# A change to a kernel

A Trainium2 kernel in raw Bass. Each change is traced through the code before it is run; then its result is given, and at the end why.

## The inputs

From the reference program:

~~~python
kernel_name = 'mk_flamingo_gated_d1_seqx_r8_e0e1d5'
~~~

The reference program's inputs, by name, type and shape:

~~~text
x: float32 [32, 64, 512]
ctx_4096: float32 [32, 64, 512]
g_xattn: float32 [1]
g_ffn: float32 [1]
L0_xattn_Wq: float32 [512, 512]
L0_xattn_bq: float32 [512]
L0_xattn_Wk: float32 [512, 512]
L0_xattn_bk: float32 [512]
L0_ffn_W_gate: float32 [512, 8]
L0_ffn_b_gate: float32 [8]
L0_ffn_W_e: float32 [8, 512, 512]
L0_ffn_b_e: float32 [8, 512]
~~~

## The kernel

This version passes the check below. Parts that the changes do not touch are left out, as marked.

~~~python
import concourse.bass as bass
from concourse import mybir
from contextlib import ExitStack
fp32 = mybir.dt.float32
fp32r = mybir.dt.float32r
fp16 = mybir.dt.float16
bf16 = mybir.dt.bfloat16
i32 = mybir.dt.int32
u32 = mybir.dt.uint32
ALU = mybir.AluOpType
ACT = mybir.ActivationFunctionType
AX = mybir.AxisListType
ds = bass.ds
P = 128
B, S, D = 32, 64, 512
E, TOPK = 8, 2
KC = D // P
N = B * S
TJ = 2
GT = TJ * P
GROUPS = N // GT
TILES = N // P
XR = 4
BLOCKS = (TOPK * N - E) // P + E
BU = 4
TURNS = (BLOCKS - 1) // BU
BW = BLOCKS + BLOCKS % 2
PIECES = E * KC
GP = PIECES // GROUPS
SCALE = float(D) ** -0.5
EPS = 1e-5
assert GROUPS % 2 == 0 and GP % 2 == 0 and BLOCKS > TURNS * BU
def gated_xattn_moe(nc, x, ctx_, g_x, g_f, Wq, bq, Wk, bk, Wg, bg, We, be, out):
# ... lines 34 to 37 left out
    h_dram = nc.dram_tensor("h_dram", [N, D], fp32, kind="Internal").ap()
    h_v = h_dram.rearrange("(g j p) d -> p g j d", j=TJ, p=P)
    ctx = ExitStack()
    with ctx:
        def sb_in(stack, name, shape, dt):
            return stack.enter_context(nc.sbuf_tensor(name, shape, dt))
        def sem(name):
            return ctx.enter_context(nc.semaphore(name))
        def sb(name, shape, dt):
            return sb_in(ctx, name, shape, dt)
        we_hi = sb("we_hi", [P, E * KC, D], fp32r)
        we_lo = sb("we_lo", [P, E * KC, D], fp32r)
        ident = sb("ident", [P, P], fp32)
        earlier = sb("earlier", [P, P], bf16)
# ... lines 52 to 58 stand in the diff
        half_neg = sb("half_neg", [P, TJ], fp32)
# ... lines 60 to 70 stand in the diff
        gate = sb("gate", [1, 1], fp32)
        add_at = sb("add_at", [P, BU], u32)
        expert_of = sb("expert_of", [1, BW], i32)
        s1 = ExitStack()
        x_sb = sb_in(s1, "x_sb", [P, XR, TJ, D], fp32)
        s0 = ExitStack()
# ... lines 77 to 83 stand in the diff
        gT = sb_in(s1, "gT", [P, KC, GT], fp32)
        cT = sb_in(s1, "cT", [P, TJ, KC, P], fp32)
        hT = sb_in(s1, "hT", [P, TJ, KC, P], fp32)
        c_sb = sb_in(s1, "c_sb", [P, 2, TJ, D], fp32)
        m_hi = sb_in(s1, "m_hi", [P, KC, D], fp32r)
        m_lo = sb_in(s1, "m_lo", [P, KC, D], fp32r)
        a_sb = sb_in(s1, "a_sb", [P, TJ, D], fp32)
        h_sb = sb_in(s1, "h_sb", [P, TJ, D], fp32)
        w_raw = sb_in(s1, "w_raw", [P, 2, D], fp32)
# ... lines 93 to 103 stand in the diff
        neg_peak = sb_in(s1, "neg_peak", [P, TJ], fp32)
        exp_sum = sb_in(s1, "exp_sum", [P, TJ], fp32)
        exp_inv = sb_in(s1, "exp_inv", [P, TJ], fp32)
        att_gain = sb_in(s1, "att_gain", [P, TJ], fp32)
        st1 = sb_in(s1, "st1", [P, TJ, 6], fp32)
        mv1 = sb_in(s1, "mv1", [P, TJ, 2], fp32)
        ve1 = sb_in(s1, "ve1", [P, TJ], fp32)
        rstd1 = sb_in(s1, "rstd1", [P, TJ], fp32)
        st2 = sb_in(s1, "st2", [P, TJ, 6], fp32)
        mv2 = sb_in(s1, "mv2", [P, TJ, 2], fp32)
        ve2 = sb_in(s1, "ve2", [P, TJ], fp32)
        rstd2 = sb_in(s1, "rstd2", [P, TJ], fp32)
        logit = sb_in(s1, "logit", [P, TJ, E], fp32)
        best = sb_in(s1, "best", [P, TJ, E], fp32)
        best_at = sb_in(s1, "best_at", [P, TJ, E], u32)
        best_f = sb_in(s1, "best_f", [P, TJ, TOPK], fp32)
        mask = sb_in(s1, "mask", [P, TJ, E], bf16)
        s1.close()
        s2 = ExitStack()
        be_sb = sb_in(s2, "be_sb", [P, E, D], fp32)
        in_slot = sb_in(s2, "in_slot", [P, TOPK * TILES, P], fp16)
        in_blk = sb_in(s2, "in_blk", [P, TOPK * TILES, BW], fp16)
        prod = sb_in(s2, "prod", [P, TILES, E], fp32)
        rank_of = sb_in(s2, "rank_of", [P, TOPK, TILES], fp32)
        first_of = sb_in(s2, "first_of", [P, TOPK, TILES], fp32)
        rank_i = sb_in(s2, "rank_i", [P, TOPK, TILES], i32)
        slot_i = sb_in(s2, "slot_i", [P, TOPK, TILES], i32)
        blk_i = sb_in(s2, "blk_i", [P, TOPK, TILES], i32)
        rank_blk = sb_in(s2, "rank_blk", [P, TOPK, TILES], fp32)
        count_i = sb_in(s2, "count_i", [P, E], i32)
        nblk_i = sb_in(s2, "nblk_i", [P, E], i32)
        nblk = sb_in(s2, "nblk", [P, E], fp32)
        blk_end = sb_in(s2, "blk_end", [P, E], fp32)
        blk_first = sb_in(s2, "blk_first", [P, E], fp32)
# ... lines 138 to 163 stand in the diff
        x_first = [sem(f"x_first{g}") for g in range(3)]
# ... lines 165 to 173 stand in the diff
        g_done = sem("g_done"); g_evac = sem("g_evac")
        scores_done = sem("scores_done"); peak_done = sem("peak_done"); neg_done = sem("neg_done")
        exp_done = sem("exp_done"); inv_done = sem("inv_done"); att_gain_done = sem("att_gain_done")
# ... lines 177 to 184 stand in the diff
        row_in = [sem(f"row_in{u}") for u in range(BU)]
        xT_done = sem("xT_done"); xT_hi_done = sem("xT_hi_done"); xT_lo_done = sem("xT_lo_done")
        y_done = sem("y_done"); y_biased = sem("y_biased"); y_ready = sem("y_ready"); added = sem("added")
        gather_known = sem("gather_known"); add_known = sem("add_known")
        block = ctx.enter_context(nc.Block())
        @block.sync
        def _(sp):
            sp.dma_start(wq_sb[:, :, :], Wq.rearrange("(p k) x -> p k x", p=P)).then_inc(proj_in, 16)
            sp.dma_start(wk_sb[:, :, :], Wk.rearrange("(p k) x -> p k x", p=P)).then_inc(proj_in, 16)
            sp.dma_start(x_sb[:, 0], x_v[:, 0]).then_inc(x_first[0], 16)
            sp.dma_start(bqk[:, 0, :], bq.rearrange("(p k) -> p k", p=P)).then_inc(bias_in, 16)
            sp.dma_start(bqk[:, 1, :], bk.rearrange("(p k) -> p k", p=P)).then_inc(bias_in, 16)
            sp.dma_start(x_sb[:, 1], x_v[:, 1]).then_inc(x_first[1], 16)
            sp.dma_start(c_sb[:, 0], c_v[:, 0]).then_inc(c_first, 16)
            sp.dma_start(gates[:, 0:1], g_x[None, :].to_broadcast([P, 1])).then_inc(small_in, 16)
            sp.dma_start(gates[:, 1:2], g_f[None, :].to_broadcast([P, 1])).then_inc(small_in, 16)
            sp.dma_start(bg_sb[:, :], bg[None, :].to_broadcast([P, E])).then_inc(small_in, 16)
            sp.dma_start(wg_sb[:, :, :], Wg.rearrange("(k p) e -> p k e", p=P)).then_inc(small_in, 16)
# ... lines 203 to 217 stand in the diff
                sp.wait_ge(pv_done, TJ * g + TJ)
# ... lines 219 to 241 stand in the diff
        @block.scalar
        def _(act):
            def load_w(n, buf):
                act.dma_start(w_raw[:, buf:buf + 1, :], we_v[:, ds(n, 1), :]).then_inc(w_in[buf], 16)
            def piece_hi(g, q, more):
                n = GP * g + q
                if more and (q or not isinstance(g, int) or g):
                    act.wait_ge(w_lo_done, n)
                    load_w(n + 1, (q + 1) % 2)
                act.wait_ge(w_in[q % 2], 16 * (GP // 2 * g + q // 2 + 1))
                nc.scalar.copy(we_hi[:, ds(n, 1), :], w_raw[:, q % 2:q % 2 + 1, :]).then_inc(w_hi_done, 1)
            load_w(0, 0)
            load_w(1, 1)
            act.wait_ge(small_in, 64)
            nc.scalar.activation(tanh_g[:, :], gates[:, :], ACT.Tanh).then_inc(tanh_done, 1)
            for c in range(KC):
                act.wait_ge(m_done, c + 1)
# ... lines 259 to 285 stand in the diff
                        e = nc.scalar.activation(p_sb[rr, j, r0:r0 + S], s_sb[rr, j], ACT.Exp,
# ... lines 287 to 303 stand in the diff
            group(GROUPS - 1, False, True)
            evac_h(GROUPS - 1)
            def block_hi(b, u):
                act.wait_ge(xT_done, b + 1)
                nc.scalar.copy(xT_hi[:, u], tbv[u]).then_inc(xT_hi_done, 1)
            with act.Fori(0, TURNS) as i:
                for u in range(BU):
                    block_hi(i * BU + u, u)
            for b in range(TURNS * BU, BLOCKS):
                block_hi(b, b % BU)
        @block.vector
        def _(dve):
# ... lines 316 to 319 left out
            nc.vector.memset(p_sb[:, :, :], 0.0).then_inc(const_done, 1)
            nc.vector.memset(ones8[:, :], 1.0)
            nc.vector.memset(taken[:, :], 0.0).then_inc(mask_step, 1)
            def stats1(q, g):
                for j in range(TJ):
                    nc.vector.bn_stats(st1[:, j], x_sb[:, ds(g % XR, 1), j]).then_inc(st1_step, 1)
                dve.drain()
                for j in range(TJ):
                    nc.vector.bn_aggr(mv1[:, j], st1[:, j]).then_inc(st1_step, 1)
                dve.wait_ge(st1_step, 5 * q + 4)
                nc.vector.tensor_scalar(ve1[:, :], mv1[:, :, 1], EPS, None, ALU.add).then_inc(st1_step, 1)
            def norm1(q, g, first):
                dve.wait_ge(rstd1_done, q + 1)
                for j in range(TJ):
                    if not first:
                        dve.wait_ge(aT_done, TJ * (q - 1) + j + 1)
                    nc.vector.tensor_scalar(a_sb[:, j], x_sb[:, ds(g % XR, 1), j], mv1[:, j, 0:1],
                                            rstd1[:, j:j + 1], ALU.subtract, ALU.mult).then_inc(a_ready, 1)
# ... lines 338 to 389 stand in the diff
                                            ALU.add, ALU.max, accum_out=peak[rr, j:j + 1]).then_inc(peak_done, 1)
# ... lines 391 to 438 stand in the diff
                    norm1(g + 2, g + 2, False)
# ... lines 440 to 457 stand in the diff
                    nc.vector.bn_stats(st2[:, j], x_sb[:, ds(g % XR, 1), j]).then_inc(st2_step, 1)
                dve.drain()
                for j in range(TJ):
# ... lines 461 to 483 stand in the diff
                if c:
                    after(2)
                nc.vector.tensor_tensor(prod[:, :, :], rank[:, :, :], chosen[:, c], ALU.mult).then_inc(route_step, 1)
                after(2 * c + 1)
                nc.vector.tensor_reduce(rank_of[:, c], prod[:, :, :], AX.X, ALU.add).then_inc(route_step, 1)
            after(4)
            nc.vector.tensor_copy(rank_i[:, :, :], rank_of[:, :, :]).then_inc(route_step, 1)
            after(5)
# ... lines 492 to 496 left out
            nc.vector.tensor_copy(slot_of[:, :, :], slot_i[:, :, :]).then_inc(route_step, 1)
            nc.vector.tensor_copy(rank_blk[:, :, :], blk_i[:, :, :]).then_inc(route_step, 1)
            dve.wait_ge(count_done, 1)
            nc.vector.tensor_scalar(count_i[:, :], cnt_ps, float(P - 1), None, ALU.add).then_inc(route_step, 1)
# ... lines 501 to 506 left out
            nc.vector.tensor_tensor_scan(blk_end[:, :], ones8[:, :], nblk[:, :], 0.0, ALU.mult,
                                         ALU.add).then_inc(route_step, 1)
            after(13)
            nc.vector.tensor_tensor(blk_first[:, :], blk_end[:, :], nblk[:, :], ALU.subtract).then_inc(route_step, 1)
            for c in range(TOPK):
                after(14 + 2 * c)
                nc.vector.tensor_tensor(prod[:, :, :], chosen[:, c], blk_first[:, None, :].to_broadcast([P, TILES, E]),
                                        ALU.mult).then_inc(route_step, 1)
                after(15 + 2 * c)
                nc.vector.tensor_reduce(first_of[:, c], prod[:, :, :], AX.X, ALU.add).then_inc(route_step, 1)
            after(18)
            nc.vector.tensor_tensor(blk_of[:, :, :], rank_blk[:, :, :], first_of[:, :, :],
                                    ALU.add).then_inc(route_step, 1)
            after(19)
            for c in range(TOPK):
                for t in range(TILES):
                    n = c * TILES + t
                    nc.vector.tensor_scalar(in_slot[:, n], iota_p[:, :], slot_of[:, c, t:t + 1], None,
                                            ALU.is_equal).then_inc(slot_hot, 1)
                    nc.vector.tensor_scalar(in_blk[:, n], iota_blk[:, :], blk_of[:, c, t:t + 1],
                                            token1[:, t:t + 1], ALU.is_equal, ALU.mult).then_inc(blk_hot, 1)
            nc.vector.tensor_tensor(past[:, :, :], iota_blk[0:1, :, None].to_broadcast([1, BW, E]),
                                    blk_end[0:1, None, :].to_broadcast([1, BW, E]), ALU.is_ge).then_inc(route_step, 1)
            after(20)
            nc.vector.tensor_reduce(n_past[:, :], past[:, :, :], AX.X, ALU.add).then_inc(route_step, 1)
# ... lines 532 to 535 left out
            nc.vector.tensor_scalar(gather_row[:, :], table_ps, -1.0, 0.0, ALU.add, ALU.max).then_inc(rows_known, 1)
            nc.vector.tensor_scalar(pad_at[:, :], table_ps, 0.0, pad_row[:, 0:1], ALU.is_equal,
                                    ALU.mult).then_inc(route_step, 1)
            after(22)
            nc.vector.scalar_tensor_tensor(add_row[:, :], table_ps, -1.0, pad_at[:, :], ALU.add,
                                           ALU.add).then_inc(rows_known, 1)
# ... lines 542 to 544 left out
            def block_lo(b, u):
                dve.wait_ge(xT_hi_done, b + 1)
                nc.vector.tensor_tensor(xT_lo[:, u], tbv[u], xT_hi[:, u].bitcast(fp32),
                                        ALU.subtract).then_inc(xT_lo_done, 1)
            def block_y(b, u, first):
                e = dve.value_load(expert_of[0:1, ds(b, 1)], min_val=0, max_val=E - 1)
                dve.wait_ge(y_done, b + 1)
                nc.vector.tensor_tensor(y_raw[:, u], yb[u][:, :], be_sb[:, ds(e, 1), :], ALU.add).then_inc(y_biased, 1)
# ... lines 553 to 555 left out
                nc.vector.tensor_scalar(y_sb[:, u], y_raw[:, u], 0.0, ffn_gain[:, 0:1], ALU.max,
                                        ALU.mult).then_inc(y_ready, 1)
# ... lines 558 to 570 left out
        def _(pool):
            def piece_lo(g, q):
                n = GP * g + q
                pool.wait_ge(w_hi_done, n + 1)
                nc.gpsimd.tensor_tensor(we_lo[:, ds(n, 1), :], w_raw[:, q % 2:q % 2 + 1, :],
                                        we_hi[:, ds(n, 1), :].bitcast(fp32), ALU.subtract).then_inc(w_lo_done, 1)
            def rstd(q, steps, var_eps, rstd_, done):
                pool.wait_ge(steps, 5 * q + 5)
                nc.gpsimd.tensor_tensor(rstd_[:, :], var_eps[:, :], half_neg[:, :], ALU.pow).then_inc(done, 1)
# ... lines 580 to 597 left out
            def group(g, ahead):
                if ahead:
                    rstd(g + 2, st1_step, ve1, rstd1, rstd1_done)
                for q in range(GP):
                    piece_lo(g, q)
                rstd(g, st2_step, ve2, rstd2, rstd2_done)
# ... lines 604 to 611 left out
            def add(b, u):
                pool.indirect_dma_start(out=out, out_offset=bass.IndirectOffsetOnAxis(ap=add_at[:, u:u + 1], axis=0),
                                        in_=y_sb[:, u, :], in_offset=None, compute_op=ALU.add).then_inc(added, 16)
# ... lines 615 to 618 left out
            pool.wait_ge(h_stored, 16 * GROUPS)
# ... lines 620 to 622 left out
            pool.wait_ge(x1_stored, 16 * GROUPS)
            pool.wait_ge(pad_stored, 16)
            def turn(b, u, first, more):
                v = (u + 1) % BU
                nc.gpsimd.tensor_copy(add_at[:, u:u + 1], add_row[:, ds(b, 1)]).then_inc(add_known, 1)
                if more:
                    pool.wait_ge(xT_done, b + 2)
                    nc.gpsimd.tensor_copy(gather_at[:, v:v + 1], gather_row[:, ds(b + BU + 1, 1)]).then_inc(gather_known, 1)
# ... lines 631 to 633 left out
                if not first:
                    pool.wait_ge(added, 16 * b)
                nc.gpsimd.tensor_tensor(gate[:, :], gate[:, :], gate[:, :], ALU.add)
                add(b, u)
# ... lines 638 to 645 left out
            with pool.Fori(1, TURNS - 1) as i:
# ... lines 647 to 652 left out
        def _(pe):
            def chunks4(dst, src, done, lane):
                for k in range(KC):
                    t = nc.tensor.transpose(dst[:, k * P:(k + 1) * P], src(k), ident[:, :])
                t.then_inc(done, 1)
            def product3(dst, k3, k_hi, k_lo, rhs_hi, rhs_lo):
                for k in range(k3):
                    nc.tensor.matmul(dst, k_hi(k), rhs_hi(k), start=(k == 0), stop=False)
                    nc.tensor.matmul(dst, k_hi(k), rhs_lo(k), start=False, stop=False)
                    last = nc.tensor.matmul(dst, k_lo(k), rhs_hi(k), start=False, stop=(k == k3 - 1))
                return last
            pe.wait_ge(proj_in, 32)
            for c in range(KC):
                for k in range(KC):
                    m = nc.tensor.matmul(m_ps[c][:, :], wq_sb[:, k, c * P:(c + 1) * P], wk_sb[:, k, :],
# ... lines 668 to 785 stand in the diff
                pe.wait_ge(blk_hot, n + 1)
                m = nc.tensor.matmul(table_ps, in_slot[:, n], in_blk[:, n], start=(n == 0), stop=(n == TOPK * TILES - 1))
            m.then_inc(table_done, 1)
            def transpose_rows(b, u, arrived):
                pe.wait_ge(row_in[u], arrived)
                chunks4(tb[u], lambda k: rows[:, u, k * P:(k + 1) * P], xT_done, u)
            def block_product(b, u, first):
                e = pe.value_load(expert_of[0:1, ds(b, 1)], min_val=0, max_val=E - 1)
                pe.wait_ge(xT_lo_done, b + 1)
                if not first:
                    pe.wait_ge(y_biased, b - BU + 1)
                product3(yb[u][:, :], KC, lambda k: xT_hi[:, u, k, :], lambda k: xT_lo[:, u, k, :],
                         lambda k: we_hi[:, ds(e * KC + k, 1), :], lambda k: we_lo[:, ds(e * KC + k, 1), :]).then_inc(y_done, 1)
# ... lines 799 to 804 left out
            with pe.Fori(1, TURNS) as i:
# ... lines 806 to 829 left out
~~~

## The check

Each version is built for the chip and then run in the instruction-level simulator with its race detector on. The run must end, and the outputs must be finite and agree with the reference within bounds. A version can fail by a data race, a semaphore race, a deadlock, NaN or inf, wrong values, a read of memory that it has not written, or a refusal by the build. The simulator fills memory that was never written with NaN and refuses most reads of bytes that still belong to an earlier tile. The race detector takes semaphore waits and drains, with what follows from them, as order. Queue order serves between TensorE's matmuls and transposes, except in the row-tile case below; on another engine it does not order a compute instruction's write after an earlier compute instruction's read, whatever the distance. It also counts as data races, when nothing orders them, two engines on one PSUM bank and 32-partition quadrant, reads included; two matmuls from different row tiles of one tiling mode into one bank and quadrant; and two Pool instructions in which different Q7 cores both read or both write the same 16 partitions, the cores being counted from each operand's start partition. A wait on an engine's compute instruction covers its earlier compute instructions. Most reads of SBUF or PSUM bytes last written under another tensor's name are refused, padding included.

## Change 1, to the kernel above

~~~diff
--- before.py
+++ after.py
@@ -52,7 +52,7 @@
         ones_b = sb("ones_b", [P, P], bf16)
         ones8 = sb("ones8", [P, E], fp32)
         iota_e = sb("iota_e", [P, E], fp32)
-        iota_p = sb("iota_p", [P, P], fp32)
+        iota_p = sb("iota_p", [P, P], fp16)
         iota_blk = sb("iota_blk", [P, BW], fp32)
         token1 = sb("token1", [P, TILES], fp32)
         pad_row = sb("pad_row", [P, 1], fp32)
@@ -60,11 +60,9 @@
         gates = sb("gates", [P, 2], fp32)
         tanh_g = sb("tanh_g", [P, 2], fp32)
         ffn_gain = sb("ffn_gain", [P, 1], fp32)
-        chosen = sb("chosen", [P, TOPK, TILES, E], fp32)
+        chosen = sb("chosen", [P, TOPK, TILES, E], bf16)
         rank = sb("rank", [P, TILES, E], fp32)
         taken = sb("taken", [P, E], bf16)
-        slot_of = sb("slot_of", [P, TOPK, TILES], fp32)
-        blk_of = sb("blk_of", [P, TOPK, TILES], fp32)
         gather_row = sb("gather_row", [P, BW], u32)
         add_row = sb("add_row", [P, BW], u32)
         gather_at = sb("gather_at", [P, BU], u32)
@@ -77,7 +75,7 @@
         wq_sb = sb_in(s0, "wq_sb", [P, KC, D], fp32)
         wk_sb = sb_in(s0, "wk_sb", [P, KC, D], fp32)
         bqk = sb_in(s0, "bqk", [P, 2, KC], fp32)
-        bq_rows = sb_in(s0, "bq_rows", [P, KC, P], fp32)
+        bk_rows = sb_in(s0, "bk_rows", [P, KC, P], fp32)
         s0.close()
         aT_hi = sb_in(s1, "aT_hi", [P, KC, GT], fp32r)
         aT_lo = sb_in(s1, "aT_lo", [P, KC, GT], fp32r)
@@ -93,11 +91,10 @@
         wg_sb = sb_in(s1, "wg_sb", [P, KC, E], fp32)
         bg_sb = sb_in(s1, "bg_sb", [P, E], fp32)
         w_vec = sb_in(s1, "w_vec", [P, KC], fp32)
-        u_vec = sb_in(s1, "u_vec", [P, KC, 2], fp32r)
+        u_rows = sb_in(s1, "u_rows", [P, D], fp32)
         bb = sb_in(s1, "bb", [P, 1], fp32)
         s_sb = sb_in(s1, "s_sb", [P, TJ, S], fp32)
         p_sb = sb_in(s1, "p_sb", [P, TJ, P], fp32)
-        pT_sb = sb_in(s1, "pT_sb", [P, TJ, P], fp32)
         row_sum = sb_in(s1, "row_sum", [P, TJ], fp32)
         row_term = sb_in(s1, "row_term", [P, TJ], fp32)
         peak = sb_in(s1, "peak", [P, TJ], fp32)
@@ -138,26 +135,27 @@
         past = sb_in(s2, "past", [1, BW, E], fp32)
         n_past = sb_in(s2, "n_past", [1, BW], fp32)
         pad_at = sb_in(s2, "pad_at", [P, BW], fp32)
+        slot_of = sb_in(s2, "slot_of", [P, TOPK, TILES], fp32)
+        blk_of = sb_in(s2, "blk_of", [P, TOPK, TILES], fp32)
         rows = sb_in(s2, "rows", [P, BU, D], fp32)
         xT_hi = sb_in(s2, "xT_hi", [P, BU, KC, P], fp32r)
         xT_lo = sb_in(s2, "xT_lo", [P, BU, KC, P], fp32r)
         y_raw = sb_in(s2, "y_raw", [P, BU, D], fp32)
         y_sb = sb_in(s2, "y_sb", [P, BU, D], fp32)
         s2.close()
-        tp = [ctx.enter_context(nc.psum_tensor(f"tp{i}", [P, D], fp32)) for i in range(2)]
+        tp = [ctx.enter_context(nc.psum_tensor(f"tp{i}", [P, D], fp32)) for i in range(3)]
         gb = [ctx.enter_context(nc.psum_tensor(f"gb{i}", [P, D], fp32)) for i in range(2)]
         sc = [ctx.enter_context(nc.psum_tensor(f"sc{i}", [P, D], fp32)) for i in range(2)]
-        pvb = ctx.enter_context(nc.psum_tensor("pvb", [P, D], fp32))
         mb = ctx.enter_context(nc.psum_tensor("mb", [P, D], fp32))
         m_ps = [gb[0], gb[1], sc[0], sc[1]]
-        w_ps, u_ps, bb_ps = mb[:, 0:KC], mb[:, KC:2 * KC], mb[:, 2 * KC:2 * KC + 1]
-        r_ps = mb[:, 16:16 + 2 * TJ].rearrange("p (j c) -> p j c", c=2)
+        w_ps, bb_ps, u_ps = mb[:, 0:KC], mb[:, KC:KC + 1], tp[2]
         l_ps = mb[:, 32:32 + TJ * E].rearrange("p (j e) -> p j e", e=E)
         rk_ps = mb[:, 64:64 + TJ * E].rearrange("p (j e) -> p j e", e=E)
         cnt_ps = mb[:, 96:96 + E]
-        table_ps = pvb[:, 0:BW]
-        tb = [tp[0], tp[1], mb, pvb]
+        table_ps = sc[0][:, 0:BW]
+        tb = [tp[0], tp[1], tp[2], mb]
         yb = [gb[0], gb[1], sc[0], sc[1]]
+        c_tp, a_tp, h_tp = (0, 1), (2, 0), (1, 2)
         tpv = [t[:, :].rearrange("p (k t) -> p k t", k=KC) for t in tp]
         tbv = [t[:, :].rearrange("p (k t) -> p k t", k=KC) for t in tb]
         proj_in = sem("proj_in"); bias_in = sem("bias_in"); small_in = sem("small_in")
@@ -165,9 +163,9 @@
         x_in = sem("x_in"); c_first = sem("c_first"); c_in = sem("c_in"); w_in = [sem(f"w_in{k}") for k in range(2)]; be_in = sem("be_in")
         x1_stored = sem("x1_stored"); h_stored = sem("h_stored"); pad_stored = sem("pad_stored")
         filled = sem("filled"); const_done = sem("const_done"); tanh_done = sem("tanh_done"); gain_done = sem("gain_done")
-        bq_spread = sem("bq_spread")
+        bk_spread = sem("bk_spread")
         m_done = sem("m_done"); vec_done = sem("vec_done"); m_hi_done = sem("m_hi_done"); m_lo_done = sem("m_lo_done")
-        vec_evac = sem("vec_evac"); u_hi_done = sem("u_hi_done")
+        vec_evac = sem("vec_evac")
         st1_step = sem("st1_step"); rstd1_done = sem("rstd1_done"); a_ready = sem("a_ready")
         aT_done = sem("aT_done"); aT_hi_done = sem("aT_hi_done"); aT_lo_done = sem("aT_lo_done")
         cT_done = sem("cT_done"); cT_evac = sem("cT_evac")
@@ -177,8 +175,8 @@
         pt_done = sem("pt_done"); pt_evac = sem("pt_evac"); pv_done = sem("pv_done"); x1_ready = sem("x1_ready")
         st2_step = sem("st2_step"); rstd2_done = sem("rstd2_done"); h_ready = sem("h_ready")
         hT_done = sem("hT_done"); hT_evac = sem("hT_evac"); logits_done = sem("logits_done"); mask_step = sem("mask_step")
-        mask_ready = sem("mask_ready"); misc_done = sem("misc_done"); row_summed = sem("row_summed")
-        misc_read = sem("misc_read")
+        mask_ready = sem("mask_ready"); ranks_done = sem("ranks_done"); row_summed = sem("row_summed")
+        ranks_read = sem("ranks_read"); terms_done = sem("terms_done"); logits_read = sem("logits_read")
         w_hi_done = sem("w_hi_done"); w_lo_done = sem("w_lo_done")
         count_done = sem("count_done"); route_step = sem("route_step"); slot_hot = sem("slot_hot"); blk_hot = sem("blk_hot")
         table_done = sem("table_done"); rows_known = sem("rows_known"); expert_known = sem("expert_known")
@@ -203,15 +201,16 @@
             sp.dma_start(x_sb[:, 2], x_v[:, 2]).then_inc(x_first[2], 16)
             sp.dma_start(c_sb[:, 1], c_v[:, 1]).then_inc(c_in, 16)
             sp.dma_start(x_sb[:, 3], x_v[:, 3]).then_inc(x_in, 16)
-            def store(g, first):
+            def store_x1(g):
                 sp.wait_ge(x1_ready, TJ * g + TJ)
                 sp.dma_start(out_v[:, ds(g, 1)], x_sb[:, ds(g % XR, 1)]).then_inc(x1_stored, 16)
+            def store_h(g, first):
                 sp.wait_ge(h_ready, TJ * g + TJ)
                 if not first:
                     sp.wait_ge(h_stored, 16 * g)
                 sp.dma_start(h_v[:, ds(g, 1)], h_sb[:, None]).then_inc(h_stored, 16)
+            def load_x(g):
                 sp.wait_ge(x1_stored, 16 * g + 16)
-            def load_x(g):
                 sp.wait_ge(x_in, 16 * g + 16)
                 sp.dma_start(x_sb[:, ds(g % XR, 1)], x_v[:, ds(g + XR, 1)]).then_inc(x_in, 16)
             def load_c(g, parity):
@@ -219,23 +218,23 @@
                 sp.wait_ge(c_in, 16 * g + 16)
                 sp.dma_start(c_sb[:, parity:parity + 1], c_v[:, ds(g + 2, 1)]).then_inc(c_in, 16)
             sp.dma_start(out[N:N + P, :], x.rearrange("b s d -> (b s) d")[0:P, :]).then_inc(pad_stored, 16)
-            store(0, True)
-            sp.wait_ge(pad_stored, 16)
-            load_c(0, 0)
-            load_x(0)
-            store(1, False)
-            load_c(1, 1)
-            load_x(1)
+            def group(g, parity, first):
+                store_x1(g)
+                load_c(g, parity)
+                load_x(g)
+                store_h(g, first)
+            group(0, 0, True)
+            group(1, 1, False)
             with sp.Fori(1, GROUPS // 2 - 2) as i:
                 for parity in range(2):
-                    g = 2 * i + parity
-                    store(g, False)
-                    load_c(g, parity)
-                    load_x(g)
+                    group(2 * i + parity, parity, False)
+            sp.wait_ge(pad_stored, 16)
             for g in range(GROUPS - XR, GROUPS):
-                store(g, False)
+                sp.wait_ge(x1_stored, 16 * g)
+                store_x1(g)
                 if g + 2 < GROUPS:
                     load_c(g, g % 2)
+                store_h(g, False)
             sp.wait_ge(h_ready, TILES)
             sp.dma_start(be_sb[:, :, :], be[None, :, :].to_broadcast([P, E, D])).then_inc(be_in, 16)
             sp.wait_ge(added, 16 * BLOCKS)
@@ -259,27 +258,26 @@
                 nc.scalar.copy(m_hi[:, c], m_ps[c][:, :]).then_inc(m_hi_done, 1)
             def evac_a(g, j):
                 act.wait_ge(aT_done, TJ * g + j + 1)
-                nc.scalar.copy(aT_hi[:, :, j * P:(j + 1) * P], tpv[j]).then_inc(aT_hi_done, 1)
-            def evac_g(g, pieces):
-                for c in range(KC):
-                    if pieces and c % 2 == 0:
-                        piece_hi(g - 1, 2 + c // 2, True)
-                    act.wait_ge(g_done, KC * g + c + 1)
-                    nc.scalar.activation(gT[:, c], gb[c % 2][:, 0:GT], ACT.Identity,
-                                         bias=w_vec[:, c:c + 1]).then_inc(g_evac, 1)
+                nc.scalar.copy(aT_hi[:, :, j * P:(j + 1) * P], tpv[a_tp[j]]).then_inc(aT_hi_done, 1)
+            def evac_g(g, c):
+                act.wait_ge(g_done, KC * g + c + 1)
+                nc.scalar.activation(gT[:, c], gb[c % 2][:, 0:GT], ACT.Identity,
+                                     bias=w_vec[:, c:c + 1]).then_inc(g_evac, 1)
             for j in range(TJ):
                 evac_a(0, j)
             act.wait_ge(vec_evac, 1)
-            evac_g(0, False)
+            for c in range(KC):
+                evac_g(0, c)
             act.wait_ge(const_done, 1)
             def group(g, first, last):
                 for j in range(TJ):
                     act.wait_ge(cT_done, TJ * g + j + 1)
-                    nc.scalar.copy(cT[:, j], tpv[j]).then_inc(cT_evac, 1)
-                for j in range(TJ):
-                    if not last:
+                    nc.scalar.copy(cT[:, j], tpv[c_tp[j]]).then_inc(cT_evac, 1)
+                if not last:
+                    for j in range(TJ):
                         evac_a(g + 1, j)
-                    piece_hi(g, j, True)
+                piece_hi(g, 0, True)
+                for j in range(TJ):
                     act.wait_ge(neg_done, TJ * g + j + 1)
                     for r0 in (0, S):
                         rr = slice(r0, r0 + S)
@@ -287,17 +285,21 @@
                                                  bias=neg_peak[rr, j:j + 1], scale=SCALE,
                                                  accum_out=exp_sum[rr, j:j + 1])
                     e.then_inc(exp_done, 1)
+                piece_hi(g, 1, True)
+                if not last:
+                    evac_g(g + 1, 0)
+                    evac_g(g + 1, 1)
                 if not first:
                     evac_h(g - 1)
+                piece_hi(g, 2, True)
                 if not last:
-                    evac_g(g + 1, True)
-                else:
-                    piece_hi(g, 2, True)
-                    piece_hi(g, 3, False)
+                    evac_g(g + 1, 2)
+                    evac_g(g + 1, 3)
+                piece_hi(g, 3, not last)
             def evac_h(g):
                 for j in range(TJ):
                     act.wait_ge(hT_done, TJ * g + j + 1)
-                    nc.scalar.copy(hT[:, j], tpv[j]).then_inc(hT_evac, 1)
+                    nc.scalar.copy(hT[:, j], tpv[h_tp[j]]).then_inc(hT_evac, 1)
             group(0, True, False)
             with act.Fori(1, GROUPS - 1) as g:
                 group(g, False, False)
@@ -338,52 +340,47 @@
             def lo_a(g, j):
                 dve.wait_ge(aT_hi_done, TJ * g + j + 1)
                 t = slice(j * P, (j + 1) * P)
-                nc.vector.tensor_tensor(aT_lo[:, :, t], tpv[j], aT_hi[:, :, t].bitcast(fp32),
+                nc.vector.tensor_tensor(aT_lo[:, :, t], tpv[a_tp[j]], aT_hi[:, :, t].bitcast(fp32),
                                         ALU.subtract).then_inc(aT_lo_done, 1)
-            def read_misc(g, ranks, rows_):
-                dve.wait_ge(misc_done, g + 1)
-                last = None
-                if ranks:
-                    last = nc.vector.tensor_copy(rank[:, ds(TJ * (g - 2), TJ), :], rk_ps)
-                if rows_:
-                    if last is not None:
-                        last.then_inc(row_summed, 1)
-                    nc.vector.tensor_reduce(row_sum[:, :], r_ps, AX.X, ALU.add).then_inc(misc_read, 1)
-                    dve.wait_ge(misc_read, g + 1)
-                    nc.vector.tensor_scalar(row_term[:, :], row_sum[:, :], bb[:, 0:1], None,
-                                            ALU.add).then_inc(row_summed, 1)
+            def row_terms(g, first):
+                if first:
+                    dve.wait_ge(a_ready, TJ)
                 else:
-                    last.then_inc(misc_read, 1)
+                    dve.drain()
+                for j in range(TJ):
+                    nc.vector.scalar_tensor_tensor(a_sb[:, j], a_sb[:, j], 1.0, u_rows[:, :], ALU.mult, ALU.mult,
+                                                   accum_out=row_sum[:, j:j + 1]).then_inc(row_summed, 1)
+                dve.wait_ge(row_summed, TJ * g + TJ)
+                nc.vector.tensor_scalar(row_term[:, :], row_sum[:, :], bb[:, 0:1], None, ALU.add).then_inc(terms_done, 1)
+            def read_ranks(g):
+                dve.wait_ge(ranks_done, g + 1)
+                nc.vector.tensor_copy(rank[:, ds(TJ * g, TJ), :], rk_ps).then_inc(ranks_read, 1)
             dve.wait_ge(x_first[0], 16)
             stats1(0, 0)
             norm1(0, 0, True)
             dve.wait_ge(bias_in, 32)
-            nc.vector.tensor_copy(bq_rows[:, :, :], bqk[:, 0, :, None].to_broadcast([P, KC, P])).then_inc(bq_spread, 1)
+            nc.vector.tensor_copy(bk_rows[:, :, :], bqk[:, 1, :, None].to_broadcast([P, KC, P])).then_inc(bk_spread, 1)
             for c in range(KC):
                 dve.wait_ge(m_hi_done, c + 1)
                 nc.vector.tensor_tensor(m_lo[:, c], m_ps[c][:, :], m_hi[:, c].bitcast(fp32),
                                         ALU.subtract).then_inc(m_lo_done, 1)
             dve.wait_ge(vec_done, 1)
-            nc.vector.tensor_copy(u_vec[:, :, 0:1], u_ps[:, :, None]).then_inc(u_hi_done, 1)
             nc.vector.tensor_copy(bb[:, :], bb_ps)
-            nc.vector.tensor_copy(w_vec[:, :], w_ps)
-            dve.wait_ge(u_hi_done, 1)
-            nc.vector.tensor_tensor(u_vec[:, :, 1:2], u_ps[:, :, None], u_vec[:, :, 0:1].bitcast(fp32),
-                                    ALU.subtract).then_inc(vec_evac, 1)
+            nc.vector.tensor_copy(u_rows[:, :], u_ps[:, :])
+            nc.vector.tensor_copy(w_vec[:, :], w_ps).then_inc(vec_evac, 1)
             for j in range(TJ):
                 lo_a(0, j)
             dve.wait_ge(x_first[1], 16)
             stats1(1, 1)
+            dve.wait_ge(vec_evac, 1)
+            row_terms(0, True)
             norm1(1, 1, False)
             dve.wait_ge(tanh_done, 1)
             nc.vector.tensor_scalar(ffn_gain[:, :], tanh_g[:, 1:2], 1.0 / TOPK, None, ALU.mult).then_inc(gain_done, 1)
-            read_misc(0, False, True)
-            def row_terms_in(g, first):
-                return 1 if first else 2 * g
-            def soft(g, j, first):
+            def soft(g, j):
                 dve.wait_ge(scores_done, TJ * g + j + 1)
                 if j == 0:
-                    dve.wait_ge(row_summed, 1 if first else 2 * g)
+                    dve.wait_ge(terms_done, g + 1)
                 for r0 in (0, S):
                     rr = slice(r0, r0 + S)
                     nc.vector.tensor_scalar(s_sb[rr, j], sc[j][rr, r0:r0 + S], row_term[rr, j:j + 1], None,
@@ -391,48 +388,58 @@
                 dve.wait_ge(peak_done, 2 * (TJ * g + j + 1))
                 nc.vector.tensor_scalar(neg_peak[:, j:j + 1], peak[:, j:j + 1], -SCALE, None,
                                         ALU.mult).then_inc(neg_done, 1)
-            MS = 10
+            MS = 9
             def masks(g):
                 b0 = MS * g + 1
                 dve.wait_ge(logits_done, g + 1)
                 nc.vector.tensor_tensor(logit[:, :, :], l_ps, bg_sb[:, None, :].to_broadcast([P, TJ, E]),
-                                        ALU.add).then_inc(mask_step, 1)
+                                        ALU.add).then_inc(logits_read, 1)
                 dve.drain()
                 for j in range(TJ):
                     nc.vector.max(best[:, j], logit[:, j]).then_inc(mask_step, 1)
                 dve.drain()
                 for j in range(TJ):
                     nc.vector.max_index(best_at[:, j], best[:, j], logit[:, j]).then_inc(mask_step, 1)
+                dve.wait_ge(mask_step, b0 + 4)
+                nc.vector.tensor_copy(best_f[:, :, :], best_at[:, :, 0:TOPK]).then_inc(mask_step, 1)
                 dve.wait_ge(mask_step, b0 + 5)
-                nc.vector.tensor_copy(best_f[:, :, :], best_at[:, :, 0:TOPK]).then_inc(mask_step, 1)
-                dve.wait_ge(mask_step, b0 + 6)
                 for c in range(TOPK):
                     nc.vector.tensor_tensor(chosen[:, c, ds(TJ * g, TJ), :],
                                             iota_e[:, None, :].to_broadcast([P, TJ, E]),
                                             best_f[:, :, c:c + 1].to_broadcast([P, TJ, E]),
                                             ALU.is_equal).then_inc(mask_step, 1)
-                dve.wait_ge(mask_step, b0 + 8)
+                dve.wait_ge(mask_step, b0 + 7)
                 nc.vector.tensor_tensor(mask[:, :, :], chosen[:, 0, ds(TJ * g, TJ), :], chosen[:, 1, ds(TJ * g, TJ), :],
                                         ALU.add).then_inc(mask_ready, 1)
             def taken_more(g):
                 b0 = MS * g + 1
                 nc.vector.tensor_tensor(taken[:, :], taken[:, :], mask[:, 0], ALU.add).then_inc(mask_step, 1)
-                dve.wait_ge(mask_step, b0 + 9)
+                dve.wait_ge(mask_step, b0 + 8)
                 nc.vector.tensor_tensor(taken[:, :], taken[:, :], mask[:, 1], ALU.add).then_inc(mask_step, 1)
-            def group(g, first, last, second_last):
-                for j in range(TJ):
-                    if not last:
+            def norm2(g, first):
+                dve.wait_ge(rstd2_done, g + 1)
+                if not first:
+                    dve.wait_ge(hT_done, TJ * g)
+                    dve.wait_ge(h_stored, 16 * g)
+                for j in range(TJ):
+                    nc.vector.tensor_scalar(h_sb[:, j], x_sb[:, ds(g % XR, 1), j], mv2[:, j, 0:1],
+                                            rstd2[:, j:j + 1], ALU.subtract, ALU.mult).then_inc(h_ready, 1)
+            def group(g, first, last, ahead, second=False):
+                if not last:
+                    for j in range(TJ):
                         lo_a(g + 1, j)
-                    soft(g, j, first)
-                ahead = not (last or second_last)
+                for j in range(TJ):
+                    soft(g, j)
+                if not first:
+                    norm2(g - 1, second)
                 if ahead:
                     if first:
                         dve.wait_ge(x_first[2], 16)
                     else:
                         dve.wait_ge(x_in, 16 * g)
                     stats1(g + 2, g + 2)
-                if not first:
-                    masks(g - 1)
+                if not last:
+                    row_terms(g + 1, False)
                 dve.wait_ge(exp_done, TJ * g + TJ)
                 nc.vector.reciprocal(exp_inv[:, :], exp_sum[:, :]).then_inc(inv_done, 1)
                 if ahead:
@@ -440,18 +447,17 @@
                 dve.wait_ge(inv_done, g + 1)
                 nc.vector.tensor_scalar(att_gain[:, :], exp_inv[:, :], tanh_g[:, 0:1], None,
                                         ALU.mult).then_inc(att_gain_done, 1)
-                if not (first and last):
-                    read_misc(g + 1, not first, not last)
-                if not first:
+                if not first:
+                    masks(g - 1)
+                    read_ranks(g - 1)
                     taken_more(g - 1)
                 for j in range(TJ):
                     dve.wait_ge(pt_done, TJ * g + j + 1)
-                    nc.vector.tensor_copy(pT_sb[:, j], sc[j][:, P:2 * P]).then_inc(pt_evac, 1)
+                    nc.vector.tensor_copy(p_sb[:, j], sc[j][:, P:2 * P]).then_inc(pt_evac, 1)
                 dve.wait_ge(att_gain_done, g + 1)
-                xg = x_sb[:, ds(g % XR, 1)]
                 for j in range(TJ):
                     dve.wait_ge(pv_done, TJ * g + j + 1)
-                    nc.vector.scalar_tensor_tensor(x_sb[:, ds(g % XR, 1), j], pvb[:, :], att_gain[:, j:j + 1],
+                    nc.vector.scalar_tensor_tensor(x_sb[:, ds(g % XR, 1), j], sc[j][:, :], att_gain[:, j:j + 1],
                                                    x_sb[:, ds(g % XR, 1), j], ALU.mult, ALU.add).then_inc(x1_ready, 1)
                 dve.drain()
                 for j in range(TJ):
@@ -461,23 +467,17 @@
                     nc.vector.bn_aggr(mv2[:, j], st2[:, j]).then_inc(st2_step, 1)
                 dve.wait_ge(st2_step, 5 * g + 4)
                 nc.vector.tensor_scalar(ve2[:, :], mv2[:, :, 1], EPS, None, ALU.add).then_inc(st2_step, 1)
-                dve.wait_ge(rstd2_done, g + 1)
-                if not first:
-                    dve.wait_ge(hT_done, TJ * g)
-                    dve.wait_ge(h_stored, 16 * g)
-                for j in range(TJ):
-                    nc.vector.tensor_scalar(h_sb[:, j], x_sb[:, ds(g % XR, 1), j], mv2[:, j, 0:1],
-                                            rstd2[:, j:j + 1], ALU.subtract, ALU.mult).then_inc(h_ready, 1)
-            group(0, True, False, False)
-            with dve.Fori(1, GROUPS - 2) as g:
-                group(g, False, False, False)
-            group(GROUPS - 2, False, False, True)
+            group(0, True, False, True)
+            group(1, False, False, True, second=True)
+            with dve.Fori(2, GROUPS - 2) as g:
+                group(g, False, False, True)
+            group(GROUPS - 2, False, False, False)
             group(GROUPS - 1, False, True, False)
+            norm2(GROUPS - 1, False)
             masks(GROUPS - 1)
-            read_misc(GROUPS + 1, True, False)
+            read_ranks(GROUPS - 1)
             taken_more(GROUPS - 1)
-            dve.wait_ge(misc_read, GROUPS + 2)
-            step = 0
+            dve.wait_ge(ranks_read, GROUPS)
             def after(n):
                 dve.wait_ge(route_step, n)
             for c in range(TOPK):
@@ -668,118 +668,107 @@
                                          start=(k == 0), stop=(k == KC - 1))
                 m.then_inc(m_done, 1)
             pe.wait_ge(bias_in, 32)
-            for dst, w, b in ((w_ps, wk_sb, 0), (u_ps, wq_sb, 1)):
-                for c in range(KC):
-                    for k in range(KC):
-                        nc.tensor.matmul(dst[:, c:c + 1], w[:, k, c * P:(c + 1) * P], bqk[:, b, k:k + 1],
-                                         start=(k == 0), stop=(k == KC - 1))
-            pe.wait_ge(bq_spread, 1)
+            for c in range(KC):
+                for k in range(KC):
+                    nc.tensor.matmul(w_ps[:, c:c + 1], wk_sb[:, k, c * P:(c + 1) * P], bqk[:, 0, k:k + 1],
+                                     start=(k == 0), stop=(k == KC - 1))
+            pe.wait_ge(bk_spread, 1)
             for k in range(KC):
-                m = nc.tensor.matmul(bb_ps, bq_rows[:, k, :], bqk[:, 1, k:k + 1], start=(k == 0), stop=(k == KC - 1))
+                nc.tensor.matmul(bb_ps, bk_rows[:, k, :], bqk[:, 0, k:k + 1], start=(k == 0), stop=(k == KC - 1))
+            for k in range(KC):
+                m = nc.tensor.matmul(u_ps[:, :], bk_rows[:, k, :], wq_sb[:, k, :], start=(k == 0), stop=(k == KC - 1))
             m.then_inc(vec_done, 1)
             def transpose_a(g, j):
                 pe.wait_ge(a_ready, TJ * g + j + 1)
-                chunks4(tp[j], lambda k: a_sb[:, j, k * P:(k + 1) * P], aT_done, j)
+                chunks4(tp[a_tp[j]], lambda k: a_sb[:, j, k * P:(k + 1) * P], aT_done, j)
             def product_g(g, c, first):
                 if not first or c >= 2:
                     pe.wait_ge(g_evac, KC * g + c - 1)
                 cc = slice(c * P, (c + 1) * P)
                 product3(gb[c % 2][:, 0:GT], KC, lambda k: m_hi[:, k, cc], lambda k: m_lo[:, k, cc],
                          lambda k: aT_hi[:, k, :], lambda k: aT_lo[:, k, :]).then_inc(g_done, 1)
-            def row_terms(first):
-                for j in range(TJ):
-                    t = slice(j * P, (j + 1) * P)
-                    for k in range(KC):
-                        nc.tensor.matmul(r_ps[:, j], aT_hi[:, k, t], u_vec[:, k, :], start=(k == 0), stop=False)
-                        m = nc.tensor.matmul(r_ps[:, j], aT_lo[:, k, t], u_vec[:, k, :], start=False, stop=(k == KC - 1))
-                return m
             pe.wait_ge(const_done, 2)
+            pe.wait_ge(vec_evac, 1)
             for j in range(TJ):
                 transpose_a(0, j)
             pe.wait_ge(m_lo_done, KC)
             pe.wait_ge(aT_lo_done, TJ)
             for c in range(KC):
                 product_g(0, c, True)
-            pe.wait_ge(vec_evac, 1)
-            row_terms(True).then_inc(misc_done, 1)
-            def transpose_h(g, waits):
+            def transpose_h(g):
                 for j in range(TJ):
                     pe.wait_ge(h_ready, TJ * g + j + 1)
-                    waits(j)
-                    chunks4(tp[j], lambda k: h_sb[:, j, k * P:(k + 1) * P], hT_done, j)
-            def logits(g):
+                    chunks4(tp[h_tp[j]], lambda k: h_sb[:, j, k * P:(k + 1) * P], hT_done, j)
+            def logits(g, first):
                 pe.wait_ge(hT_evac, TJ * g + TJ)
-                pe.wait_ge(misc_read, g + 2)
+                if not first:
+                    pe.wait_ge(ranks_read, g)
                 for j in range(TJ):
                     for k in range(KC):
                         m = nc.tensor.matmul(l_ps[:, j], hT[:, j, k, :], wg_sb[:, k, :], start=(k == 0), stop=(k == KC - 1))
                 m.then_inc(logits_done, 1)
             def ranks(g):
                 pe.wait_ge(mask_ready, g + 1)
+                pe.wait_ge(logits_read, g + 1)
                 nc.tensor.matmul(rk_ps[:, 0], earlier[:, :], mask[:, 0], start=True, stop=False)
                 m = nc.tensor.matmul(rk_ps[:, 0], ones_b[:, :], taken[:, :], start=False, stop=True)
                 nc.tensor.matmul(rk_ps[:, 1], earlier[:, :], mask[:, 1], start=True, stop=False)
                 nc.tensor.matmul(rk_ps[:, 1], ones_b[:, :], mask[:, 0], start=False, stop=False)
                 return nc.tensor.matmul(rk_ps[:, 1], ones_b[:, :], taken[:, :], start=False, stop=True)
-            def group(g, parity, first, last):
+            def group(g, parity, first, last, second=False):
                 if first:
                     pe.wait_ge(c_first, 16)
                 else:
                     pe.wait_ge(c_in, 16 * g)
                 for j in range(TJ):
-                    chunks4(tp[j], lambda k: c_sb[:, parity, j, k * P:(k + 1) * P], cT_done, j)
+                    chunks4(tp[c_tp[j]], lambda k: c_sb[:, parity, j, k * P:(k + 1) * P], cT_done, j)
+                if not last:
+                    for j in range(TJ):
+                        if j == 1:
+                            pe.wait_ge(cT_evac, TJ * g + 1)
+                        transpose_a(g + 1, j)
+                pe.wait_ge(g_evac, KC * g + KC)
                 for j in range(TJ):
                     pe.wait_ge(cT_evac, TJ * g + j + 1)
-                    if not last:
-                        transpose_a(g + 1, j)
-                    pe.wait_ge(g_evac, KC * g + KC)
                     if not first:
-                        pe.wait_ge(pt_evac, TJ * (g - 1) + j + 1)
+                        pe.wait_ge(x1_ready, TJ * (g - 1) + j + 1)
                     for k in range(KC):
                         m = nc.tensor.matmul(sc[j][:, 0:P], gT[:, k, j * P:(j + 1) * P], cT[:, j, k, :],
                                              start=(k == 0), stop=(k == KC - 1))
                     m.then_inc(scores_done, 1)
-                if not first:
-                    if last:
-                        transpose_h(g - 1, lambda j: None)
-                    else:
-                        transpose_h(g - 1, lambda j: pe.wait_ge(aT_lo_done, TJ * (g + 1) + j + 1))
                 if not last:
                     pe.wait_ge(aT_lo_done, TJ * (g + 1) + TJ)
                     product_g(g + 1, 0, False)
                     product_g(g + 1, 1, False)
                 if not first:
-                    logits(g - 1)
+                    transpose_h(g - 1)
                 if not last:
                     product_g(g + 1, 2, False)
+                if not first:
+                    logits(g - 1, second)
+                if not last:
                     product_g(g + 1, 3, False)
-                done = None
-                if not first:
-                    done = ranks(g - 1)
-                if not last:
-                    if first:
-                        pe.wait_ge(misc_read, 1)
-                    done = row_terms(False)
-                done.then_inc(misc_done, 1)
                 for j in range(TJ):
                     pe.wait_ge(exp_done, TJ * g + j + 1)
                     nc.tensor.transpose(sc[j][:, P:2 * P], p_sb[:, j], ident[:, :]).then_inc(pt_done, 1)
+                if not first:
+                    ranks(g - 1).then_inc(ranks_done, 1)
                 for j in range(TJ):
                     pe.wait_ge(pt_evac, TJ * g + j + 1)
-                    if j or not first:
-                        pe.wait_ge(x1_ready, TJ * g + j)
-                    nc.tensor.matmul(pvb[:, :], pT_sb[:, j], c_sb[:, parity, j, :], start=True, stop=True).then_inc(pv_done, 1)
+                    nc.tensor.matmul(sc[j][:, :], p_sb[:, j], c_sb[:, parity, j, :], start=True, stop=True).then_inc(pv_done, 1)
             pe.wait_ge(small_in, 64)
             group(0, 0, True, False)
-            with pe.Fori(0, GROUPS // 2 - 1) as i:
-                for parity in (1, 0):
-                    group(2 * i + (2 - parity), parity, False, False)
+            group(1, 1, False, False, second=True)
+            with pe.Fori(1, GROUPS // 2 - 1) as i:
+                for parity in range(2):
+                    group(2 * i + parity, parity, False, False)
+            group(GROUPS - 2, 0, False, False)
             group(GROUPS - 1, 1, False, True)
-            transpose_h(GROUPS - 1, lambda j: None)
-            logits(GROUPS - 1)
-            ranks(GROUPS - 1).then_inc(misc_done, 1)
-            pe.wait_ge(misc_read, GROUPS + 2)
-            pe.wait_ge(mask_step, 10 * GROUPS + 1)
+            transpose_h(GROUPS - 1)
+            logits(GROUPS - 1, False)
+            ranks(GROUPS - 1).then_inc(ranks_done, 1)
+            pe.wait_ge(ranks_read, GROUPS)
+            pe.wait_ge(mask_step, 9 * GROUPS + 1)
             nc.tensor.matmul(cnt_ps, ones_b[:, :], taken[:, :], start=True, stop=True).then_inc(count_done, 1)
             for n in range(TOPK * TILES):
                 pe.wait_ge(slot_hot, n + 1)
~~~

### Trace

1. The diff, hunk by hunk.
 - `iota_p` becomes fp16 and `chosen` bf16; `slot_of` and `blk_of` move to the s2 stack.
 - `bq_rows` becomes `bk_rows`. `u_vec` becomes `u_rows` [P, D]. `pT_sb` goes.
 - PSUM: `tp` grows to three banks and `pvb` goes. `table_ps` moves to `sc[0]`, `tb` changes, and `c_tp`, `a_tp`, `h_tp` assign banks.
 - Semaphores: `misc_*` is replaced by `ranks_done`, `ranks_read`, `terms_done`, `logits_read`; `u_hi_done` goes.
 - SP: `store` splits into `store_x1` and `store_h`, the `x1_stored` wait moves into `load_x`, and the group order is store_x1, load_c, load_x, store_h. `pad_stored` is waited for later.
 - ACT: pieces and evacuations are reordered.
 - DVE: `row_terms` computes on `a_sb` in place, `norm2(g-1)` runs in group g, `MS` is 9, pT lands in `p_sb`, and pv is read from `sc[j]`.
 - PE: new order, and pv is written to `sc[j]`.

2. PSUM size. tp 3 + gb 2 + sc 2 + mb 1 = 8 banks of 2 KiB, which is exactly the PSUM per partition. In `mb`, w uses columns 0..3, bb column 4, l 32..47, rk 64..79, cnt 96..103. Nothing overlaps.

3. Do the `tp` rotations collide? In group g, c goes to tp0 and tp1. tp0 last held a(g, j=1), whose DVE reader was waited for by `pe.wait_ge(aT_lo_done, TJ * (g + 1) + TJ)` one group earlier. tp1 last held h(g-2, j=0), covered by `pe.wait_ge(hT_evac, ...)` in logits. a(g+1,0) takes tp2 after h(g-2,1), covered by the same wait. a(g+1,1) takes tp0 after `cT_evac` 2g+1. h(g-1,0) takes tp1 after `cT_evac` 2g+2, and h(g-1,1) takes tp2 after `aT_lo_done`. At the start, a(0,0) overwrites `u_ps` in tp2; `pe.wait_ge(vec_evac, 1)` stands before it, and the DVE copy of `u_ps` precedes the incrementing copy. The rotation holds.

4. The `sc[j]` bank. Scores(g) wait for `x1_ready` 2(g-1)+j+1, the last reader of pv(g-1). The transpose into columns 128..255 follows `exp_done`, which follows DVE's score read through `neg_done`. pv waits for `pt_evac` before writing all 512 columns. The matmul has `start=True`, so stale bits are cleared. For a g=1 trip, j=1: `x1_ready` 2, `exp_done` 4, `pt_evac` 4. These agree.

5. `p_sb` as its own transpose. The diagonal blocks are written by Exp, and the copy writes a block-diagonal transpose, so the off-diagonal zeros remain zero. PE's transpose read is waited for by `pt_done`. Exp(g+1) follows `neg_done`, after scores(g+1), after pv(g) on PE's queue. The values stay right.

6. `row_terms` in place. Call 0 runs after `lo_a(0, j)`, hence after `aT_hi_done`, hence after PE's transposes read `a_sb`. Later calls follow `lo_a(g + 1, j)` and a drain. `dve.wait_ge(row_summed, TJ * g + TJ)` completes the in-place writes before `norm1` rewrites the tile. u as rows is Σ bk·Wq, the same vector as before, and bb is bk·bq.

7. Counts. `mask_step` starts at 1 from the memset; each group adds 2 max, 2 max_index, 1 best_f, 2 chosen, 2 taken = 9. The waits b0+4, +5, +7, +8 and `9 * GROUPS + 1` fit. `ranks_done` and `ranks_read` climb by 1 per group; logits(g-1) waits for `ranks_read` g-1, with the g=1 trip left without a wait by `second`.

8. Does the new order lock? PE product_g(g+1, 2) needs `g_evac` of piece 0, which ACT issues before `evac_h(g - 1)`. `evac_h(g - 1)` needs `transpose_h`, which PE issues before product 2, and that needs `norm2(g-1)`, which DVE issues after soft(g). norm2(g-1) needs `rstd2_done` g from Pool's group g-1, whose pieces depend only on ACT's group g-1. No cycle appears.

9. The x slots. SP's group 0 is now:
 - `store_x1(0)`: waits `x1_ready` 2, stores slot 0.
 - `load_c(0, 0)`: waits `pv_done` 2 and `c_in` 16.
 - `load_x(0)`: waits `x1_stored` 16 and `x_in` 16 (the slot-3 load), then `sp.dma_start(x_sb[:, ds(g % XR, 1)], x_v[:, ds(g + XR, 1)])` writes slot 0 with x group 4.
 - `store_h(0, True)`: only here comes the wait for `h_ready` 2.

 Who still needs slot 0 holding x1 of group 0? After `x1_ready`, DVE reads it in `bn_stats(st2[:, j], x_sb[...])`, and then `norm2(0, ...)` reads `x_sb[:, ds(g % XR, 1), j]`. That call now sits in DVE's group 1, after lo_a(2) and soft(1).

10. Does any wait hold the load behind those reads? `x1_ready` is incremented by the scalar_tensor_tensor that precedes `bn_stats`. `x1_stored` counts only the store DMA. `pv_done` is raised before `x1_ready`. `x_in` 16 comes from an unrelated load. `h_ready`, the semaphore whose increments come with the norm2 reads, is waited for after `load_x` is issued. The old `store` waited for `h_ready` before returning, so the old load was ordered. In the other direction, does norm2(0) precede or follow the load by some wait? It waits for `rstd2_done` 1, from Pool, which depends on the statistics and not on SP; the load and the read have no order either way.

11. A middle trip, g=5: the load writes slot 1 with group 9 after `x1_stored` 96; norm2(5) runs in DVE's group 6, with waits `hT_done` 10 and `h_stored` 80. Neither covers the load of slot 1. The last groups, GROUPS-4 on, load no x. Thus every load, from the first, races with its group's norm2 read and the `st2` reads. Since norm2 waits for soft(g+1), new x may also land first and give wrong h.

12. Remaining places, briefly. `x1_stored` stays chained, by load_x or by the added wait `16 * g`. `pad_stored` is waited for in SP before its tail, and Pool waits for it too. The `iota_p` writer and the startup lines are left out; no verdict is taken from them. The bf16 `chosen` and fp16 iota hold small integers up to 127 exactly.

13. Weighing. One fault stands: the DMA write of `x_sb` slot g%4 in `load_x(g)` is unordered against DVE's reads in `bn_stats` and `norm2(g)`. It is present for group 0 already, and no printed wait closes it. Wrong values would be its consequence, but the race detector meets the unordered pair first. The forecast is a data race in SBUF.

Verdict before the run: it fails with a data race (chance of passing: 3 in 100).

### Result

The version failed with a data race.

~~~text
RaceCondition: Single-core race (core 0)
WRITE(x_sb) without proper synchronization with prior op READ(x_sb) which is DVE instruction #60, but this WRITE is only synchronized with DVE instructions through #59. The current op is SDMA packets on HWDGE queue of SP (qSPDynamicHW) engines 0,1,2,3,4,5,6,7,8,9,10,11,12,13,14,15 (#17 on engine 0).
Prior Instruction I-519 : DVE BNStats out=[dt.float32@st2_set:[[12, 128], [1, 6]]] in=[dt.float32@x_sb_set:[[4096, 128], [1, 512]]]  update:S[st2_step]++1
Current Instruction I-74 :  SP DMACopy wait:S[x_in]>=16 out=[dt.float32@x_sb_set:[[4096, 128], [512, 2], [1, 512]]] in=[dt.float32@in_x_set+524288:[[512, 128], [65536, 2], [1, 512]]] queue=qSPDynamicHW mode=Copy oob_is_err=True cce_op=AluOpType.bypass single_packet=False ant_dge_precooked=True  update:S[x_in]+=16
~~~

## Trying a fix

Steps 9, 10 and 13 found it: I-74, waiting for `x_in` 16, is `load_x(0)`; I-519, DVE #60, is a `bn_stats` behind `x1_ready`. `h_ready` must precede the load. The tail's `be_sb` load likewise lost its wait for the last x1 store out of `x_sb`.

~~~diff
--- before.py
+++ after.py
@@ -222,6 +222,6 @@
                 store_x1(g)
                 load_c(g, parity)
+                store_h(g, first)
                 load_x(g)
-                store_h(g, first)
             group(0, 0, True)
             group(1, 1, False)
@@ -237,4 +237,5 @@
                 store_h(g, False)
             sp.wait_ge(h_ready, TILES)
+            sp.wait_ge(x1_stored, 16 * GROUPS)
             sp.dma_start(be_sb[:, :, :], be[None, :, :].to_broadcast([P, E, D])).then_inc(be_in, 16)
             sp.wait_ge(added, 16 * BLOCKS)
~~~

`h_ready` 2g+2 comes from `norm2(g)` and covers the earlier `bn_stats`, so every load follows both reads. DVE raises it in group g+1 and needs that load only at `stats1(g+4)` in group g+2, so no cycle forms. The x1 count reaches 16 * GROUPS before `be_sb` overlays `x_sb`. The remaining risk is a hidden fault in left-out lines or in the reordered engines; the printed waits there recount correctly. Chance of passing: 85 in 100.

The patched version passed the check.

The pass confirms that `store_h` ahead of `load_x` cures the race; the patched version was not run on a chip. The early refill is given up: x group g+4 again waits for `norm2(g)`, while `store_x1` and `load_c` stay ahead of the h wait. The added `x1_stored` wait in the tail was not tested alone. Both DMAs use SP's queue, where ring order may already hold that read before the write, so it may be more order than needed.

## Why change 1 failed

A DMA write that one engine issues into a slot that another engine reads needs a wait that covers the last of those reads; a finished store out of the slot says nothing of the reads that DVE makes after `x1_ready`. The rule comes from the check. Before the change, `store` waited for `h_ready` 2g+2 ahead of every `load_x` call. A chip is exposed too: the engines run independently and nothing holds the load, so new x can land first and h comes out wrong; not run.

The trace in hindsight. The forecast was right, and steps 9 and 10 decided it. Step 11 is false where it takes g=5 as a middle trip whose load writes group 9 into slot 1: GROUPS is 2048 / 256 = 8, so there is no group 9, and SP calls `load_x` only for g = 0 to 3. As the same step says, the tail loads no x, and g=5 belongs to it. The point holds for g=2 and g=3, the trips of the loop. The patched version settles that the bank rotation, the in-place `row_terms`, the `p_sb` reuse, the nine `mask_step` increments and the wait order raise no fault in the check.

To carry over. When a change splits or reorders the queue that refills a ring slot, list every reader of the slot, including those moved into a later group, and check that the waits before the refill together cover all of them: on each engine, its last read.
